# A change to a kernel

A Trainium2 kernel in raw Bass. Each change is traced through the code before it is run; then its result is given, and at the end why.

## The inputs

From the reference program:

~~~python
kernel_name = 'mk_xattn_ffn_d2_seqx_r8_b44a02'
~~~

The reference program's inputs, by name, type and shape:

~~~text
x: float32 [64, 64, 128]
ctx_1024: float32 [64, 64, 128]
mask_1x1xSxS2_ik0: int32 [1, 1, 64, 64]
mask_BxSxS2_ik1: int32 [64, 64, 64]
L0_xattn_w_q: float32 [128, 128]
L0_xattn_w_k: float32 [128, 128]
L0_xattn_w_v: float32 [128, 128]
L0_xattn_w_o: float32 [128, 128]
L0_ffn_w_router: float32 [8, 128]
L0_ffn_w1: float32 [128, 2048]
L0_ffn_w2: float32 [2048, 128]
L1_xattn_wq_kernel: float32 [128, 128]
L1_xattn_wq_bias: float32 [128]
L1_xattn_wk_kernel: float32 [128, 128]
L1_xattn_wk_bias: float32 [128]
L1_xattn_wv_kernel: float32 [128, 128]
L1_xattn_wv_bias: float32 [128]
L1_xattn_wo_kernel: float32 [128, 128]
L1_xattn_wo_bias: float32 [128]
L1_ffn_router_w: float32 [8, 128]
L1_ffn_w1: float32 [8, 128, 512]
L1_ffn_w2: float32 [8, 512, 128]
~~~

## The kernel

This version passes the check below. Parts that the changes do not touch are left out, as marked.

~~~python
import numpy as np
import concourse.bass as bass
from concourse import mybir
from contextlib import ExitStack
F32, F16, BF16 = mybir.dt.float32, mybir.dt.float16, mybir.dt.bfloat16
I32, U32 = mybir.dt.int32, mybir.dt.uint32
ALU, ACT, AX = mybir.AluOpType, mybir.ActivationFunctionType, mybir.AxisListType
B, S, D, H = 64, 64, 128, 16
HD = D // H
P = 128
T = B * S
NT = T // P
SB = 4
ST_TOK = SB * S
STEPS = B // SB
PAIRS = SB // 2
G = 4
HPG = H // G
HP = H // 2
STACK = 4
E = 8
# ... lines 22 to 25 left out
ROW = D + 2
# ... lines 27 to 35 left out
        self.sem, self.per = sem, per
    def after(self, n, k=None):
        return n * self.per + (self.per if k is None else k)
def build(nc, a, out):
    ctx = ExitStack()
    with ctx:
# ... lines 42 to 47 left out
        def signal(name, per=1):
            return Signal(sem(name), per)
# ... lines 50 to 53 left out
        rows = [sb(f"rows{p}", [P, PAIRS, ROW]) for p in range(2)]
        token2 = sb("token2", [P, NT])
# ... lines 56 to 65 left out
        ident_b = cstb[:, 0:P]
# ... lines 67 to 72 left out
        wk = [[sb(f"wk{l}{s}", [P, D], F16) for s in range(2)] for l in range(2)]
        wv = [[sb(f"wv{l}{s}", [P, D], F16) for s in range(2)] for l in range(2)]
        wo = [[sb(f"wo{l}{s}", [P, D], F16) for s in range(2)] for l in range(2)]
        wr = [[sb(f"wr{l}{s}", [P, E], F16) for s in range(2)] for l in range(2)]
        w1 = [[sb(f"w1{l}{s}", [P, E * FF[l]], F16) for s in range(2)] for l in range(2)]
        w2 = [[sb(f"w2{l}{s}", [P, E * FT[l] * D], F16) for s in range(2)] for l in range(2)]
# ... lines 79 to 85 left out
        bias3 = sb("bias3", [3, 3, D], BF16)
# ... lines 87 to 99 left out
        xn = sb("xn", [P, 2, D])
        xn2 = sb("xn2", [P, 2, D])
# ... lines 102 to 111 left out
        nmax = sb("nmax", [P, PAIRS, H])
        nm1 = sb("nm1", [P, PAIRS, H])
        nm3 = sb("nm3", [P, PAIRS, 3, H], BF16)
        nmt = sb("nmt", [3 * H, ST_TOK], BF16)
        p_f = sb("p_f", [P, HP, ST_TOK])
        attn_f = kbd[0][:, :, :, :, :].rearrange("p g b h t -> p (g b h t)").bitcast(F32)[:, 0:8 * D].rearrange("p (n d) -> p n d", d=D)
        cst_f = kbd[1][:, :, :, :, :].rearrange("p g b h t -> p (g b h t)").bitcast(F32)[:, 0:(5 + HP) * P]
        p_rows = p_f[0:3, :, :].rearrange("p h t -> p (h t)").rearrange("p (n d) -> p n d", d=D)
        bias_row, brow_t = p_rows[:, 0:4], p_rows[:, 4:8]
        brow_parts = [p_rows[:, 8:12], p_rows[:, 12:16], p_rows[:, 8:12]]
        p_hi = sb("p_hi", [P, HP, ST_TOK], F16)
        p_lo = sb("p_lo", [P, HP, ST_TOK], F16)
        rden = sb("rden", [P, PAIRS, H])
        o = sb("o", [P, PAIRS, D])
# ... lines 126 to 132 left out
        chosen_f = sb("chosen_f", [P, PAIRS, 2])
        onehot = sb("onehot", [P, PAIRS, 2, E], BF16)
        run = sb("run", [P, E])
        slot_all = sb("slot_all", [P, PAIRS, E])
        slot_one = sb("slot_one", [P, PAIRS, 2, E])
        slot_f = sb("slot_f", [P, PAIRS, 2])
        slot_u = [sb(f"slot_u{p}", [P, PAIRS, 2], U32) for p in range(2)]
# ... lines 140 to 145 left out
        tcmp, tadd = (p_f[:, :, :].rearrange("p h t -> p (h t)")[:, c:c + SLOT_TILES * E].rearrange("p (i e) -> p i e", e=E)
# ... lines 147 to 155 left out
        hf = [p_f[:, 2 * p:2 * p + 2, :].rearrange("p h t -> p (h t)") for p in range(2)]
        h_hi = [p_hi[:, 2 * p:2 * p + 2, :].rearrange("p h t -> p (h t)") for p in range(2)]
        h_lo = [p_lo[:, 2 * p:2 * p + 2, :].rearrange("p h t -> p (h t)") for p in range(2)]
        ys = [p_f[:, 4 + p // 2, (p % 2) * D:(p % 2 + 1) * D] for p in range(FU)]
        dst = sb("dst", [P, FU], U32)
        YT, YB = 4, 3
        yb = [stage[:, p * 2 * YT * D:(p + 1) * 2 * YT * D].rearrange("p (t k d) -> p t k d", k=2, d=D) for p in range(YB)]
        fill = sb("fill", [P, ROW])[:, :]
        W01 = ctx.enter_context(nc.psum_tensor("W01", [P, 1024], F32))
        W = [W01[:, 0:512], W01[:, 512:1024], ps("W2"), ps("W3")]
        SC = [ps(f"SC{i}") for i in range(2)]
        SCT = [ps(f"SCT{i}") for i in range(2)]
# ... lines 168 to 176 left out
        ln1 = signal("ln1", 7)
        rs1 = signal("rs1")
# ... lines 179 to 191 left out
        vl = signal("vl", 2)
        s_mm = signal("s_mm", 4)
        mx = signal("mx", 4)
        nms = signal("nms", 4)
        nt_mm = signal("nt_mm")
        nt_ev = signal("nt_ev")
        st_mm = signal("st_mm", 4)
        ex = signal("ex", 8)
        pl = signal("pl", 4)
        pv_mm = signal("pv_mm")
        pvn = signal("pvn", 4)
        ot_mm = signal("ot_mm")
        ot_hi = signal("ot_hi")
        ot_lo = signal("ot_lo")
        oo_mm = signal("oo_mm")
# ... lines 207 to 214 stand in the diff
        slotted = signal("slotted")
        scattered = signal("scattered", 16 * 2 * PAIRS)
        rt_mm = signal("rt_mm")
        rt_hi = signal("rt_hi")
        rt_lo = signal("rt_lo")
        lg_mm = signal("lg_mm")
        top = signal("top", 4)
        rr_dve = sem("rr_dve")
# ... lines 223 to 257 left out
        def wait_step(eng, sig, l, j, k=None):
            if isinstance(j, int):
                j = min(j, STEPS - 1)
                if l * STEPS + j < 0:
                    return
            eng.wait_ge(sig.sem, sig.after(l * STEPS + j, k))
        def apart(eng):
            eng.sem_inc(passed, 1)
# ... lines 266 to 277 left out
        def in_range(j):
            return not isinstance(j, int) or 0 <= j < STEPS
# ... lines 280 to 282 left out
        def prologue_sync(sp):
# ... lines 284 to 290 left out
            sp.dma_start(stage[:, 2048:4096].rearrange("p (k d) -> p k d", d=D), w_dram[0, "w2"]).then_inc(ld_ffw[1], 16)
# ... lines 292 to 294 left out
            sp.dma_start(stage[:, :].rearrange("p (k d) -> p k d", d=D), w_dram[1, "w2"]).then_inc(ld_ffw[3], 16)
# ... lines 296 to 467 left out
        def between_pool(pool, i):
            if i in (0, STEPS - 1):
# ... lines 470 to 472 left out
                nc.gpsimd.partition_all_reduce(amax[:, cols], amax[:, cols], P, bass.bass_isa.ReduceOp.absmax).then_inc(pre_pool, 1)
        def between_act(act, i):
            n = {2: 0, 3: 1, STEPS + 1: 2, STEPS + 2: 3}.get(i)
            if n is not None:
                w, l, col, src = FFW[n]
                act.wait_ge(pre_dve, mark["ffw_scale", l])
                nc.scalar.activation(w[l][0][:, :], src, ACT.Copy, scale=scl[:, col[l]:col[l] + 1]).then_inc(pre_act, 1)
# ... lines 480 to 483 left out
        def mask1_pe(pe):
            pe.wait_ge(pre_dve, mark["biasn1"])
            for u in range(NT // 8):
                if u >= 2:
                    pe.wait_ge(pre_act, HI_DONE + 4 + u - 1)
                for t in range(8):
                    last = nc.tensor.transpose(W[2 + u % 2][0:S, t * S:(t + 1) * S].bitcast(BF16), biasn1[:, 8 * u + t, :], ident_b)
                last.then_inc(pre_pe, 1)
            pe.wait_ge(pre_act, HI_DONE + 4 + NT // 8)
        def mask1_act(act):
            for u in range(NT // 8):
                act.wait_ge(pre_pe, NT // 4 + 2 + u)
                nc.scalar.activation(biast1[:, u * 1024:(u + 1) * 1024], W[2 + u % 2][0:S, :].bitcast(BF16), ACT.Copy).then_inc(pre_act, 1)
        def prologue_pool(pool):
            absmax = bass.bass_isa.ReduceOp.absmax
            pool.wait_ge(pre_dve, mark["amax"])
            nc.gpsimd.partition_all_reduce(amax[:, :], amax[:, :], P, absmax).then_inc(pre_pool, 1)
        def prologue_act(act):
            c = Chain(act, pre_act)
            act.wait_ge(pre_dve, mark["scales"])
            for u in range(NT // 4):
                act.wait_ge(pre_pe, u + 1)
                c(nc.scalar.activation(ctx_hi[:, u * 512:(u + 1) * 512], W[u % 4][:, :], ACT.Copy, scale=scl[:, CTX:CTX + 1]))
            for w, l, m, col in ATTN_W:
                hi, src = dst_src(w, l, 0, m)
                c(nc.scalar.activation(hi, src, ACT.Copy, scale=scl[:, col[l]:col[l] + 1]))
            for l in range(2):
                c(nc.scalar.activation(wr[l][0][:, :], rt_f[:, l, :], ACT.Copy, scale=scl[:, WR[l]:WR[l] + 1]))
            act.wait_ge(pre_pe, NT // 4 + 1)
            c(nc.scalar.activation(biast0[:, :], W[0][0:S, 0:S // 2].bitcast(BF16), ACT.Copy))
            mark["pre_act"] = c.n
            c.wait()
        def prologue_pe(pe):
            pe.wait_ge(ld["ctx"], 16)
            pe.wait_ge(ld["cst"], 32)
            for u in range(NT // 4):
                if u >= 4:
                    pe.wait_ge(pre_dve, mark["ctx_lo", u - 4])
                for t in range(4):
                    last = nc.tensor.transpose(W[u % 4][:, t * P:(t + 1) * P], ctx_nat[:, 4 * u + t, :], ident)
                last.then_inc(pre_pe, 1)
            pe.wait_ge(pre_dve, mark["biasn0"])
            nc.tensor.transpose(W[0][0:S, 0:S // 2].bitcast(BF16), biasn0[0:S, :], ident_b[0:S, 0:S]).then_inc(pre_pe, 1)
            pe.wait_ge(pre_act, mark["pre_act"])
            pe.wait_ge(pre_dve, mark["pre_dve"])
        def tok(j):
            return j * ST_TOK, j * PAIRS
        LOGITS = slice(ST_TOK, ST_TOK + PAIRS * E)
        RANKS = slice(LOGITS.stop, LOGITS.stop + (PAIRS + 1) * E)
        def attn_pe(pe, l):
            def scores(j, p, u):
# ... lines 535 to 542 left out
                msk = biasn0[:, :] if l == 0 else biasn1[:, j * PAIRS + pair, :]
                nc.tensor.matmul(bank[:, :].rearrange("p (h k) -> p h k", k=S), ident_b,
                                 msk.unsqueeze(1).to_broadcast([P, 8, S]), start=True, stop=True)
                for gl in range(2):
                    g = 2 * hf_ + gl
                    for b2 in range(2):
                        b = 2 * pair + b2
                        last = nc.tensor.matmul(
# ... lines 551 to 553 left out
                last.then_inc(s_mm.sem, 1)
            def transposed_scores(j, p, u):
                bank = SCT[u % 2]
                if u >= 2:
                    wait_step(pe, ex, l, j, 2 * (u - 1))
                else:
                    wait_step(pe, ex, l, j - 1, 2 * (u + 3))
                if u == 0:
                    wait_step(pe, nt_ev, l, j)
                if l == 0:
                    msk = biast0[:, :].unsqueeze(1).to_broadcast([S, 2 * SB, S])
                    o_ = bank[:, :].rearrange("p (r q) -> p r q", q=S)
                else:
                    msk = biast1[:, bass.ds(j * ST_TOK, ST_TOK)].unsqueeze(1).to_broadcast([S, 2, ST_TOK])
                    o_ = bank[:, :].rearrange("p (r q) -> p r q", r=2)
                apart(pe)
                nc.tensor.matmul(o_, dup_b, msk, start=True, stop=True)
                for v in range(2):
                    hp = 2 * u + v
                    g, hh = hp // 2, hp % 2
                    for b in range(SB):
                        nc.tensor.matmul(bank[:, v * ST_TOK + b * S:v * ST_TOK + (b + 1) * S],
                                         kbd[p][:, g, b, 2 * hh:2 * hh + 2].rearrange("p h k -> p (h k)"),
                                         kq[p][:, g, ST_TOK + b * S:ST_TOK + (b + 1) * S], start=False, stop=True,
                                         skip_group_check=True)
                    last = nc.tensor.matmul(bank[:, v * ST_TOK:(v + 1) * ST_TOK], sel_b[:, hp, :], nmt[:, :],
                                            start=False, stop=True, skip_group_check=True)
                last.then_inc(st_mm.sem, 1)
            def weigh(j, p):
                wait_step(pe, pl, l, j)
                wait_step(pe, vl, l, j + 1)
                wait_step(pe, nt_ev, l, j + 1)
                wait_step(pe, rt_lo, l, j - 2)
                for pair in range(PAIRS):
                    for hp in range(HP):
                        o_ = W[pair][:, 0:288].rearrange("p (b w) -> p b w", b=2)[:, :, hp * 18:(hp + 1) * 18]
                        q_ = slice(pair * P, (pair + 1) * P)
                        ph, plo = p_hi[:, hp, q_], p_lo[:, hp, q_]
                        vh_, vl_ = (v_[p][:, 2 * pair:2 * pair + 2, hp].rearrange("p b a c -> p b (a c)") for v_ in (v_hi, v_lo))
                        nc.tensor.matmul(o_, ph, vh_, start=True, stop=False)
                        nc.tensor.matmul(o_, ph, vl_, start=False, stop=False)
                        last = nc.tensor.matmul(o_, plo, vh_, start=False, stop=True)
                last.then_inc(pv_mm.sem, 1)
            def transposes(bank, src, sig, n=2):
                for t in range(n):
                    last = nc.tensor.transpose(bank[:, t * P:(t + 1) * P], src(t), ident)
                last.then_inc(sig.sem, 1)
            def proj(out_, pairs_):
                for k, (lhs, rhs) in enumerate(pairs_):
                    last = nc.tensor.matmul(out_, lhs, rhs, start=(k == 0), stop=(k == len(pairs_) - 1))
                return last
            ones3 = ones_b[0:3, :].unsqueeze(1).to_broadcast([3, 2, P])
            def keys_queries(j):
                c_hi, c_lo = ctx_hi[:, bass.ds(j * ST_TOK, ST_TOK)], ctx_lo[:, bass.ds(j * ST_TOK, ST_TOK)]
                for w, o0, r_hi_, r_lo_, bi in ((wk, 0, c_hi, c_lo, 1), (wq, ST_TOK, x_hi[:, :], x_lo[:, :], 0)):
                    w_hi, w_lo = w[l][0][:, :], w[l][1][:, :]
                    last = proj(W[2][:, o0:o0 + ST_TOK], [(w_hi, r_hi_), (w_hi, r_lo_), (w_lo, r_hi_)])
                    if l == 1:
                        last = nc.tensor.matmul(W[2][:, o0:o0 + ST_TOK].rearrange("p (a b) -> p a b", a=2),
                                                bias3[:, bi, :], ones3, start=False, stop=True, skip_group_check=True)
                last.then_inc(kq_mm.sem, 1)
            def stack(j, g):
                if g == 0:
                    wait_step(pe, kq_lo, l, j)
                if g >= 2:
                    wait_step(pe, sk_ev, l, j, g - 1)
                elif g == 1:
                    wait_step(pe, xr, l, j - 3)
                    wait_step(pe, top, l, j - 4)
                    wait_step(pe, ranked, l, j - 5, 2)
                for w in range(2):
                    o_ = W[2 + g % 2][:, w * ST_TOK:(w + 1) * ST_TOK]
                    last = proj(o_, [(pick[:, 2 * w + s_, g].rearrange("p k x -> p (k x)"), nat[:, s_, w * ST_TOK:(w + 1) * ST_TOK])
                                     for s_ in range(2)])
                last.then_inc(sk_mm.sem, 1)
# ... lines 629 to 662 stand in the diff
                    for b in range(SB):
# ... lines 664 to 671 stand in the diff
                    transposes(W[2], lambda t: xn[:, t, :], xt_mm)
                if in_range(i):
                    scores(i, p, 0)
                    scores(i, p, 1)
                if in_range(i - 1):
                    transposed_scores(i - 1, q, 3)
                if in_range(i):
                    scores(i, p, 2)
                if in_range(i):
                    wait_step(pe, sk_ev, l, i)
                else:
                    wait_step(pe, xr, l, i - 3)
                    wait_step(pe, top, l, i - 4)
                    wait_step(pe, ranked, l, i - 5, 2)
                if in_range(i - 4):
                    wait_step(pe, hot, l, i - 4)
                    for t, parts in enumerate(([(upper_b, 0)], [(upper_b, 1), (ones_b, 0)], [(ones_b, 0), (ones_b, 1)])):
                        last = proj(W[3][:, RANKS.start + t * E:RANKS.start + (t + 1) * E],
                                    [(m_, onehot[:, t2, k, :]) for m_, t2 in parts for k in range(2)])
                    last.then_inc(rank_mm.sem, 1)
                if in_range(i - 3):
                    wait_step(pe, rt_lo, l, i - 3)
                    for t in range(2):
                        h_, l_ = r_hi[:, t * P:(t + 1) * P], r_lo[:, t * P:(t + 1) * P]
                        last = proj(W[3][:, LOGITS.start + t * E:LOGITS.start + (t + 1) * E], [(h_, wr[l][0][:, :]), (h_, wr[l][1][:, :]), (l_, wr[l][0][:, :])])
                    last.then_inc(lg_mm.sem, 1)
                if in_range(i - 2):
                    wait_step(pe, ot_lo, l, i - 2)
                    for t in range(2):
                        h_, l_ = o_hi[:, t * P:(t + 1) * P], o_lo[:, t * P:(t + 1) * P]
                        last = proj(W[3][:, t * D:(t + 1) * D], [(h_, wo[l][0][:, :]), (h_, wo[l][1][:, :]), (l_, wo[l][0][:, :])])
                        if l == 1:
                            last = nc.tensor.matmul(W[3][:, t * D:(t + 1) * D], ones_b[0:3, :], bias3[:, 2, :], start=False, stop=True,
                                                    skip_group_check=True)
                    last.then_inc(oo_mm.sem, 1)
                if in_range(i):
                    scores(i, p, 3)
# ... lines 709 to 714 stand in the diff
            keys_queries(0)
            steps(pe, body)
        def attn_act(act, l):
            def exponentials(j, g):
                wait_step(act, st_mm, l, j, g + 1)
                if g == 0:
                    wait_step(act, pv_mm, l, j - 1)
                wait_step(act, pl, l, j - 1, g + 1)
                src = SCT[g % 2][:, :].rearrange("p (h q) -> p h q", h=2)
                nc.scalar.activation(p_f[:, 2 * g:2 * g + 2, :], src, ACT.Exp, scale=der[:, l, ESC:ESC + 1]).then_inc(ex.sem, 1)
                nc.scalar.activation(p_hi[:, 2 * g:2 * g + 2, :], src, ACT.Exp, scale=der[:, l, ESC:ESC + 1]).then_inc(ex.sem, 1)
            def stack(j, p, g):
                wait_step(act, sk_mm, l, j, g + 1)
                if g == 0:
                    wait_step(act, st_mm, l, j - 2)
                nc.scalar.activation(kq[p][:, g, :], W[2 + g % 2][:, :], ACT.Copy).then_inc(sk_ev.sem, 1)
            def last_head(j, p, g):
                wait_step(act, sk_ev, l, j, g + 2)
                nc.scalar.activation(kbd[p][:, g:g + 2, :, 3, :], kq[p][:, g:g + 2, 0:ST_TOK].rearrange("p g (b k) -> p g b k", k=S), ACT.Copy,
                                     scale=headmask[:, 3:4]).then_inc(kb_a.sem, 1)
            def context_twice(j):
                wait_step(act, v_mm, l, j - 1)
                for cd, c_ in ((cd_hi, ctx_hi), (cd_lo, ctx_lo)):
                    src = c_[:, bass.ds(j * ST_TOK, ST_TOK)].rearrange("p (b k) -> p b k", k=S)
                    nc.scalar.activation(cd[:, :, :, :], src.unsqueeze(2).to_broadcast([P, SB, 2, S]), ACT.Copy).then_inc(cdup.sem, 1)
            def keys_queries(j):
                wait_step(act, kq_mm, l, j)
                wait_step(act, sk_mm, l, j - 1)
                nc.scalar.activation(nat[:, 0, :], W[2][:, :], ACT.Copy, scale=DOWN).then_inc(kq_hi.sem, 1)
            def x_halves(j):
                wait_step(act, xt_mm, l, j)
# ... lines 746 to 778 stand in the diff
                    x_halves(i + 1)
                if in_range(i):
                    wait_step(act, v_mm, l, i)
                    wait_step(act, pv_mm, l, i - 2)
                    for h2 in range(2):
                        hs = slice(h2 * S, (h2 + 1) * S)
                        src = W[0][hs, :].rearrange("p (b h a c) -> p (b h) a c", b=SB, a=2, c=HD)[:, :, h2, :]
                        nc.scalar.activation(v_hi[p][hs].rearrange("p b h a c -> p (b h) a c")[:, :, h2, 0:HD], src, ACT.Copy,
                                             scale=DOWN).then_inc(vh.sem, 1)
                if in_range(i - 1):
# ... lines 789 to 796 stand in the diff
                apart(dve)
                for t in range(2):
                    nc.vector.bn_stats(stat[:, which, t, :], src(t)).then_inc(sig.sem, 1)
                for t in range(2):
                    dve.wait_ge(sig.sem, sig.after(l * STEPS + j, t + 1))
                    apart(dve)
                    nc.vector.bn_aggr(mv[:, which, t, :], stat[:, which, t, :]).then_inc(sig.sem, 1)
                dve.wait_ge(sig.sem, sig.after(l * STEPS + j, 4))
                nc.vector.tensor_scalar(ve[:, which, :], mv[:, which, :, 1], 1e-5, None, ALU.add).then_inc(sig.sem, 1)
            def norm(sig, rsig, which, src, dst_, l_, j):
                wait_step(dve, rsig, l, j)
                for t in range(2):
                    nc.vector.tensor_scalar(dst_(t), src(t), mv[:, which, t, 0:1], rs[:, which, t:t + 1],
                                            ALU.subtract, ALU.mult).then_inc(sig.sem, 1)
            def ln1_stats(j):
                stats(ln1, 0, lambda t: x[:, j * PAIRS + t, :], l, j)
            def ln1_norm(j):
                wait_step(dve, xt_mm, l, j - 1)
                norm(ln1, rs1, 0, lambda t: x[:, j * PAIRS + t, :], lambda t: xn[:, t, :], l, j)
            def lo_of(out_, in0, s_, in1, sig, op0=ALU.mult):
                nc.vector.scalar_tensor_tensor(out=out_, in0=in0, scalar=s_, in1=in1, op0=op0, op1=ALU.subtract).then_inc(sig.sem, 1)
# ... lines 818 to 830 left out
            def sums(j):
                wait_step(dve, pv_mm, l, j)
                for b2 in range(2):
                    nc.vector.reciprocal(rden[rows_of[b2], :, :], num[b2][:, :, :, HD]).then_inc(pvn.sem, 1)
            def outputs(j, b2):
# ... lines 836 to 838 left out
                nc.vector.tensor_tensor(o[rows_of[b2], :, :].rearrange("p r (h c) -> p r h c", c=HD), num[b2][:, :, :, 0:HD],
                                        rden[rows_of[b2], :, :].unsqueeze(3).to_broadcast([S, PAIRS, H, HD]), ALU.mult).then_inc(pvn.sem, 1)
            rk = W[3][:, RANKS].rearrange("p (t e) -> p t e", e=E)
            num = [W01[b2 * S:(b2 + 1) * S, :].rearrange("p (r w) -> p r w", r=PAIRS)[:, :, b2 * 144:(b2 + 1) * 144]
# ... lines 843 to 847 left out
            def body(i, p):
                if in_range(i - 3):
                    j = i - 3
                    wait_step(dve, rt_mm, l, j - 1)
                    wait_step(dve, kept, l, j - 1)
                    norm(ln2, rs2, 1, lambda t: x[:, j * PAIRS + t, :], lambda t: xn2[:, t, :], l, j)
                if in_range(i + 1):
                    ln1_stats(i + 1)
                if in_range(i - 2):
                    wait_step(dve, ot_hi, l, i - 2)
                    lo_of(o_lo[:, :], W[0][:, 0:ST_TOK], bv_col[:, l:l + 1], o_hi[:, :], ot_lo, ALU.add)
                if in_range(i):
                    heads_apart(i, p, 0)
                if in_range(i - 4):
                    wait_step(dve, chosen, l, i - 4)
                    wait_step(dve, rank_mm, l, i - 5)
                    nc.vector.tensor_tensor(onehot[:, :, :, :].rearrange("p t k e -> p (t k) e"),
                                            iota8.unsqueeze(1).to_broadcast([P, 2 * PAIRS, E]),
                                            chosen_f[:, :, :].rearrange("p t k -> p (t k)").unsqueeze(2).to_broadcast([P, 2 * PAIRS, E]),
# ... lines 867 to 879 left out
                if in_range(i):
                    wait_step(dve, vh, l, i)
                    for h2 in range(2):
# ... lines 883 to 885 left out
                        lo_of(lo, src, DOWN, hi, vl)
                if in_range(i):
# ... lines 888 to 891 left out
                    wait_step(dve, nt_mm, l, j - 1)
                    nc.vector.tensor_copy(nm3[:, :, 0, :], nmax[:, :, :]).then_inc(nms.sem, 1)
                    wait_step(dve, nms, l, j, 1)
                    nc.vector.tensor_tensor(nm1[:, :, :], nmax[:, :, :], nm3[:, :, 0, :], ALU.subtract).then_inc(nms.sem, 1)
                    wait_step(dve, nms, l, j, 2)
                    nc.vector.tensor_copy(nm3[:, :, 1, :], nm1[:, :, :]).then_inc(nms.sem, 1)
                    wait_step(dve, nms, l, j, 3)
                    nc.vector.tensor_tensor(nm3[:, :, 2, :], nm1[:, :, :], nm3[:, :, 1, :], ALU.subtract).then_inc(nms.sem, 1)
                if in_range(i + 1):
                    keys_queries(i + 1)
                if in_range(i - 2):
                    j = i - 2
                    wait_step(dve, oo_mm, l, j)
                    xj = x[:, bass.ds(j * PAIRS, 2), :].rearrange("p t d -> p (t d)")
                    nc.vector.scalar_tensor_tensor(out=xj, in0=W[3][:, 0:ST_TOK], scalar=der[:, l, OSC:OSC + 1], in1=xj,
# ... lines 907 to 912 stand in the diff
                    wait_step(dve, oo_mm, l, i - 2)
                    wait_step(dve, chosen, l, j - 1)
                    for t in range(2):
                        apart(dve)
                        nc.vector.max(top8[:, t, :], W[3][:, LOGITS.start + t * E:LOGITS.start + (t + 1) * E]).then_inc(top.sem, 1)
                    for t in range(2):
                        wait_step(dve, top, l, j, t + 1)
                        apart(dve)
# ... lines 921 to 943 stand in the diff
                    wait_step(dve, ranked, l, i - 4, 3)
                    nc.vector.tensor_reduce(slot_f[:, :, :].rearrange("p t k -> p (t k)"), slot_one[:, :, :, :].rearrange("p t k e -> p (t k) e"),
# ... lines 946 to 951 stand in the diff
            nc.vector.tensor_copy(run[:, :], base8).then_inc(run_set, 1)
            dve.wait_ge(run_set, l + 1)
            if l:
                dve.wait_ge(comb, 1)
            ln1_stats(0)
            ln1_norm(0)
            if l:
                dve.wait_ge(comb, NCH)
            x_halves(0)
            keys_queries(0)
            steps(dve, body, (lambda i: between_dve(dve, pre, i)) if l == 0 else None)
        def attn_pool(pool, l):
            def power(which, lsig, rsig, j):
# ... lines 965 to 996 stand in the diff
                    j = i - 3
                    wait_step(pool, top, l, j)
                    wait_step(pool, hot, l, j - 1)
                    apart(pool)
                    nc.gpsimd.tensor_copy(chosen_f[:, :, :], top8i[:, :, 0:2]).then_inc(chosen.sem, 1)
                    nc.gpsimd.tensor_copy(lg8[:, bass.ds(j * PAIRS, 2), :], top8[:, :, :]).then_inc(chosen.sem, 1)
                    wait_step(pool, chosen, l, j, 1)
# ... lines 1004 to 1013 stand in the diff
            def step(ins):
                c(ins)
                c.wait()
            ve_ = nc.vector
            bc = lambda v: v.to_broadcast([P, NT, E])
            step(ve_.tensor_tensor(cnt[:, 0, :], run[:, :], base8, ALU.subtract))
            step(ve_.tensor_copy(run_i[:, :], run[:, :]))
            mark["route_counts", l] = c.n
            step(ve_.tensor_scalar(cnt_i[:, :], cnt[:, 0, :], P - 1.0, None, ALU.add))
            step(ve_.tensor_scalar(cnt_i[:, :], cnt_i[:, :], 7, None, ALU.arith_shift_right))
            step(ve_.tensor_copy(cnt[:, 1, :], cnt_i[:, :]))
            for r_, s_ in enumerate((1, 2, 4)):
                a_, b_ = cnt[:, 1 + r_, :], cnt[:, 2 + r_, :]
                step(ve_.tensor_copy(b_[:, 0:s_], a_[:, 0:s_]))
                step(ve_.tensor_tensor(b_[:, s_:], a_[:, s_:], a_[:, 0:E - s_], ALU.add))
            incl = cnt[:, 4, :]
            step(ve_.tensor_scalar(cnt[:, 5, :], cnt[:, 1, :], -float(P), float(CAP), ALU.mult, ALU.add))
            step(ve_.tensor_tensor(tcmp, iotat.unsqueeze(2).to_broadcast([P, SLOT_TILES, E]),
                                   incl.unsqueeze(1).to_broadcast([P, SLOT_TILES, E]), ALU.is_ge))
            step(ve_.tensor_reduce(texp[:, :], tcmp[:, :, 0:E - 1], AX.X, ALU.add))
            step(ve_.tensor_copy(texp_i[:, :], texp[:, :]))
            step(ve_.tensor_tensor(tadd, tcmp, cnt[:, 5, :].unsqueeze(1).to_broadcast([P, SLOT_TILES, E]), ALU.mult))
            step(ve_.tensor_reduce(first[:, :], tadd, AX.X, ALU.add))
            step(ve_.scalar_tensor_tensor(out=first[:, :], in0=iotat, scalar=float(P), in1=first[:, :], op0=ALU.mult, op1=ALU.add))
# ... lines 1038 to 1042 left out
            wait_step(dve, chosen, l, STEPS - 1)
            step(ve_.tensor_tensor(ra, lg8[:, :, :], bc(lg8[:, :, 0:1]), ALU.subtract))
            mark["route_exp", l] = c.n
            dve.wait_ge(rr_act, l + 1)
            step(ve_.tensor_reduce(rsm[:, 0, :], rb, AX.X, ALU.add))
            step(ve_.tensor_tensor(rsm[:, 1, :], rb[:, :, 0], rb[:, :, 1], ALU.add))
            if l == 1:
                step(ve_.scalar_tensor_tensor(out=rsm[:, 1, :], in0=rsm[:, 0, :], scalar=1e-9, in1=rsm[:, 1, :], op0=ALU.mult, op1=ALU.add))
# ... lines 1051 to 1058 left out
        def tiles(eng, body, before=None):
# ... lines 1060 to 1079 left out
        def expert_sync(sp, l, row_regs):
            sp.wait_ge(rr_dve, mark["route_counts", l])
            sp.load(row_regs, run_i[0:1, :])
            for e in range(E):
                row = sp.snap(row_regs[e], min_val=e * CAP, max_val=e * CAP + T)
                sp.dma_start(slots_dram[l][bass.ds(row, P), :], fill).then_inc(spared, 16)
            sp.wait_ge(rr_dve, mark["route_texp", l])
            wait_step(sp, scattered, l, STEPS - 1)
# ... lines 1088 to 1090 left out
            def load_rows(i):
                if isinstance(i, int) and i == SLOT_TILES:
                    return
                sp.load(row_regs, first_i[0:1, bass.ds(i, FU)])
                for k in range(FU):
                    row[k] = sp.snap(row_regs[k], min_val=0, max_val=SPARE_TILE)
            def body(i, u):
# ... lines 1098 to 1101 left out
                sp.dma_start(xs[u][:, :], slots_dram[l][bass.ds(row[u], P), :]).then_inc(xs_ld[u], 16)
# ... lines 1103 to 1106 left out
        def expert_pe(pe, l, expert_regs):
# ... lines 1108 to 1113 left out
            def load_experts(i):
                lo = 0 if isinstance(i, int) and i == 0 else -LAG_D
                hi = 0 if isinstance(i, int) and i == SLOT_TILES else FU
                pe.load(expert_regs[lo + LAG_D:hi + LAG_D], texp_i[0:1, bass.ds(i + lo, hi - lo)])
                for k in range(lo, hi):
                    expert[k] = pe.snap(expert_regs[k + LAG_D], min_val=0, max_val=E - 1)
            def body(i, u):
                p, q = u % 2, 1 - u % 2
                if in_tiles(i):
                    pe.wait_ge(xs_ld[u], (i // FU + 1 + l * (SLOT_TILES // FU)) * 16)
                    nc.tensor.transpose(W[p][:, 0:P], xs[u][:, 0:D], ident).then_inc(f_mm.sem, 1)
                if in_tiles(i - 1):
# ... lines 1126 to 1128 left out
                    for h in range(ft):
                        whi, wlo = (w1[l][s][:, bass.ds(e * n1 + h * P, P)] for s in range(2))
                        for k, (lh, r) in enumerate(((whi, xs_hi[q]), (whi, xs_lo[q]), (wlo, xs_hi[q]))):
                            last = nc.tensor.matmul(SC[q][:, h * P:(h + 1) * P], lh, r[:, :], start=(k == 0), stop=(k == 2))
                    last.then_inc(fu_mm.sem, 1)
                if in_tiles(i - LAG_D):
# ... lines 1135 to 1139 left out
                    for h in range(ft):
                        vhi, vlo = (w2[l][s][:, bass.ds(e * (ft * D) + h * D, D)] for s in range(2))
                        hh, hl = h_hi[p][:, h * P:(h + 1) * P], h_lo[p][:, h * P:(h + 1) * P]
                        for k, (lh, r) in enumerate(((hh, vhi), (hl, vhi), (hh, vlo))):
                            last = nc.tensor.matmul(SCT[p][:, 0:D], lh, r, start=(h == 0 and k == 0), stop=(h == ft - 1 and k == 2))
                    last.then_inc(fd_mm.sem, 1)
            tiles(pe, body, load_experts)
        def expert_act(act, l):
# ... lines 1148 to 1151 left out
            def body(i, u):
# ... lines 1153 to 1158 left out
                if in_tiles(i - LAG_Y):
# ... lines 1160 to 1162 left out
                    nc.scalar.activation(ys[v], SCT[q][:, 0:D], ACT.Copy, scale=der[:, l, YSC:YSC + 1]).then_inc(fy.sem, 1)
                if in_tiles(i):
                    wt(act, f_mm, l, i)
                    wt(act, fu_mm, l, i, back=2)
                    nc.scalar.activation(xs_hi[p][:, :], W[p][:, 0:P], ACT.Copy, scale=LN_UP).then_inc(fx_hi.sem, 1)
            tiles(act, body)
        def expert_dve(dve, l):
# ... lines 1170 to 1174 left out
            def body(i, u):
# ... lines 1176 to 1181 left out
                if in_tiles(i):
                    dve.wait_ge(xs_ld[u], (i // FU + 1 + l * (SLOT_TILES // FU)) * 16)
                    wait_sent(dve, l, i, u)
                    nc.vector.scalar_tensor_tensor(out=dst[:, u:u + 1], in0=xs[u][:, D + 1:D + 2], scalar=texp[:, bass.ds(i, 1)],
                                                   in1=xs[u][:, D:D + 1], op0=ALU.not_equal, op1=ALU.add).then_inc(fdst.sem, 1)
                if in_tiles(i - LAG_H):
                    j = i - LAG_H
                    wt(dve, fh_hi, l, j)
                    nc.vector.scalar_tensor_tensor(out=h_lo[q][:, 0:FF[l]], in0=hf[q][:, 0:FF[l]], scalar=der[:, l, HS:HS + 1],
                                                   in1=h_hi[q][:, 0:FF[l]], op0=ALU.mult, op1=ALU.subtract).then_inc(fh_lo.sem, 1)
                if in_tiles(i):
                    wt(dve, fx_hi, l, i)
                    wt(dve, fu_mm, l, i, back=2)
                    nc.vector.scalar_tensor_tensor(out=xs_lo[p][:, :], in0=W[p][:, 0:P], scalar=LN_UP, in1=xs_hi[p][:, :],
                                                   op0=ALU.mult, op1=ALU.subtract).then_inc(fx_lo.sem, 1)
# ... lines 1197 to 1216 left out
        def combine_dve(dve, l):
            for m in range(l * NCH, (l + 1) * NCH):
                dve.wait_ge(y_ld[m % YB], 16 * (m // YB + 1))
                for t in range(YT):
                    n = (m - l * NCH) * YT + t
                    nc.vector.scalar_tensor_tensor(out=x[:, n, :], in0=yb[m % YB][:, t, 0, :], scalar=gate[:, 0, n:n + 1],
                                                   in1=x[:, n, :], op0=ALU.mult, op1=ALU.add).then_inc(added1, 1)
        def combine_act(act, l):
            act.wait_ge(rr_dve, mark["route_gate", l])
            for m in range(l * NCH, (l + 1) * NCH):
                act.wait_ge(y_ld[m % YB], 16 * (m // YB + 1))
                for t in range(YT):
                    n = (m - l * NCH) * YT + t
                    y2 = yb[m % YB][:, t, 1, :]
                    nc.scalar.activation(y2, y2, ACT.Copy, scale=gate[:, 1, n:n + 1]).then_inc(weighed2, 1)
        def combine_pool(pool, l):
            for m in range(l * NCH, (l + 1) * NCH):
# ... lines 1234 to 1236 left out
                nc.gpsimd.tensor_tensor(x[:, n:n + YT, :], x[:, n:n + YT, :], yb[m % YB][:, :, 1, :], ALU.add).then_inc(comb, 1)
        block = ctx.enter_context(nc.Block())
        @block.vector
        def _(dve):
# ... lines 1241 to 1243 left out
            for l in range(2):
                attn_dve(dve, l, pre)
                wait_step(dve, ranked, l, STEPS - 1)
# ... lines 1247 to 1342 left out
~~~

## The check

Each version is built for the chip and then run in the instruction-level simulator with its race detector on. The run must end, and the outputs must be finite and agree with the reference within bounds. A version can fail by a data race, a semaphore race, a deadlock, NaN or inf, wrong values, a read of memory that it has not written, or a refusal by the build. The simulator fills memory that was never written with NaN and refuses most reads of bytes that still belong to an earlier tile. The race detector takes semaphore waits and drains, with what follows from them, as order. Queue order serves between TensorE's matmuls and transposes, except in the row-tile case below; on another engine it does not order a compute instruction's write after an earlier compute instruction's read, whatever the distance. It also counts as data races, when nothing orders them, two engines on one PSUM bank and 32-partition quadrant, reads included; two matmuls from different row tiles of one tiling mode into one bank and quadrant; and two Pool instructions in which different Q7 cores both read or both write the same 16 partitions, the cores being counted from each operand's start partition. A wait on an engine's compute instruction covers its earlier compute instructions. Most reads of SBUF or PSUM bytes last written under another tensor's name are refused, padding included.

## Change 1, to the kernel above

~~~diff
--- before.py
+++ after.py
@@ -207,8 +207,8 @@
         xr = signal("xr")
         ln2 = signal("ln2", 7)
         rs2 = signal("rs2")
-        kept = signal("kept", 2)
-        chosen = signal("chosen", 3)
+        kept = signal("kept")
+        chosen = signal("chosen", 4)
         hot = signal("hot")
         rank_mm = signal("rank_mm")
         ranked = signal("ranked", 4)
@@ -629,34 +629,28 @@
             def body(i, p):
                 q = 1 - p
                 if in_range(i - 1):
-                    wait_step(pe, nms, l, i - 1)
-                    wait_step(pe, vl, l, i - 1)
-                    apart(pe)
-                    for t in range(2):
-                        last = nc.tensor.transpose(W[0][0:3 * H, t * S:(t + 1) * S].bitcast(BF16),
-                                                   nm3[:, t].rearrange("p s h -> p (s h)"), ident_b)
-                    last.then_inc(nt_mm.sem, 1)
-                if in_range(i - 2):
-                    weigh(i - 2, p)
-                if in_range(i - 1):
                     transposed_scores(i - 1, q, 0)
                 if in_range(i):
                     stack(i, 0)
                     stack(i, 1)
                 if in_range(i - 2):
+                    weigh(i - 2, p)
+                if in_range(i):
+                    stack(i, 2)
+                    stack(i, 3)
+                if in_range(i - 1):
+                    transposed_scores(i - 1, q, 1)
+                if in_range(i - 2):
                     wait_step(pe, pvn, l, i - 2)
                     transposes(W[0], lambda t: o[:, t, :], ot_mm)
-                if in_range(i - 1):
-                    transposed_scores(i - 1, q, 1)
                 if in_range(i - 3):
                     wait_step(pe, ln2, l, i - 3)
                     wait_step(pe, pvn, l, i - 2)
                     if not in_range(i - 2):
                         wait_step(pe, rt_lo, l, i - 4)
                     transposes(W[1], lambda t: xn2[:, t, :], rt_mm)
-                if in_range(i):
-                    stack(i, 2)
-                    stack(i, 3)
+                if in_range(i - 1):
+                    transposed_scores(i - 1, q, 2)
                 if in_range(i):
                     wait_step(pe, ot_lo, l, i - 2)
                     wait_step(pe, cdup, l, i)
@@ -664,8 +658,6 @@
                         c_hi, c_lo = (c_[:, b].rearrange("p r k -> p (r k)") for c_ in (cd_hi, cd_lo))
                         last = proj(W[0][:, b * D:(b + 1) * D], [(c_hi, wv[l][0][:, :]), (c_hi, wv[l][1][:, :]), (c_lo, wv[l][0][:, :])])
                     last.then_inc(v_mm.sem, 1)
-                if in_range(i - 1):
-                    transposed_scores(i - 1, q, 2)
                 if in_range(i + 1):
                     wait_step(pe, ln1, l, i + 1)
                     wait_step(pe, sk_ev, l, i, 3)
@@ -709,6 +701,14 @@
                 if in_range(i + 1):
                     wait_step(pe, xt_lo, l, i + 1)
                     keys_queries(i + 1)
+                if in_range(i):
+                    wait_step(pe, nms, l, i)
+                    wait_step(pe, vl, l, i)
+                    apart(pe)
+                    for t in range(2):
+                        last = nc.tensor.transpose(W[0][0:3 * H, t * S:(t + 1) * S].bitcast(BF16),
+                                                   nm3[:, t].rearrange("p s h -> p (s h)"), ident_b)
+                    last.then_inc(nt_mm.sem, 1)
             wait_step(pe, ln1, l, 0)
             transposes(W[2], lambda t: xn[:, t, :], xt_mm)
             wait_step(pe, xt_lo, l, 0)
@@ -746,33 +746,27 @@
                 wait_step(act, kq_mm, l, j - 1)
                 nc.scalar.activation(x_hi[:, :], W[2][:, 0:ST_TOK], ACT.Copy, scale=LN_UP).then_inc(xt_hi.sem, 1)
             def body(i, p):
-                if in_range(i - 1):
-                    wait_step(act, nt_mm, l, i - 1)
-                    wait_step(act, st_mm, l, i - 2)
-                    nc.scalar.activation(nmt[:, :], W[0][0:3 * H, 0:P].bitcast(BF16), ACT.Copy).then_inc(nt_ev.sem, 1)
-                if in_range(i):
-                    context_twice(i)
+                if in_range(i):
+                    stack(i, p, 0)
+                    stack(i, p, 1)
                 if in_range(i - 1):
                     exponentials(i - 1, 0)
                 if in_range(i):
-                    stack(i, p, 0)
-                    stack(i, p, 1)
+                    last_head(i, p, 0)
+                    stack(i, p, 2)
+                    stack(i, p, 3)
                 if in_range(i - 2):
                     wait_step(act, ot_mm, l, i - 2)
                     wait_step(act, oo_mm, l, i - 3)
                     nc.scalar.activation(o_hi[:, :], W[0][:, 0:ST_TOK], ACT.Identity, bias=bv_col[:, l:l + 1]).then_inc(ot_hi.sem, 1)
                 if in_range(i):
-                    last_head(i, p, 0)
+                    last_head(i, p, 2)
                 if in_range(i - 1):
                     exponentials(i - 1, 1)
                 if in_range(i - 3):
                     wait_step(act, rt_mm, l, i - 3)
                     wait_step(act, lg_mm, l, i - 4)
                     nc.scalar.activation(r_hi[:, :], W[1][:, 0:ST_TOK], ACT.Copy, scale=LN_UP).then_inc(rt_hi.sem, 1)
-                if in_range(i):
-                    stack(i, p, 2)
-                    stack(i, p, 3)
-                    last_head(i, p, 2)
                 if in_range(i - 1):
                     exponentials(i - 1, 2)
                 if in_range(i + 1):
@@ -789,8 +783,15 @@
                     exponentials(i - 1, 3)
                 if in_range(i + 1):
                     keys_queries(i + 1)
+                if in_range(i):
+                    wait_step(act, nt_mm, l, i)
+                    wait_step(act, st_mm, l, i - 1)
+                    nc.scalar.activation(nmt[:, :], W[0][0:3 * H, 0:P].bitcast(BF16), ACT.Copy).then_inc(nt_ev.sem, 1)
+                if in_range(i + 1):
+                    context_twice(i + 1)
             x_halves(0)
             keys_queries(0)
+            context_twice(0)
             steps(act, body, (lambda i: between_act(act, i)) if l == 0 else None)
         def attn_dve(dve, l, pre):
             def stats(sig, which, src, l_, j):
@@ -907,6 +908,16 @@
                                                    op0=ALU.mult, op1=ALU.add).then_inc(xr.sem, 1)
                     wait_step(dve, xr, l, j)
                     stats(ln2, 1, lambda t: x[:, j * PAIRS + t, :], l, j)
+                if in_range(i - 4):
+                    j = i - 4
+                    wait_step(dve, rank_mm, l, j)
+                    if in_range(i - 2):
+                        wait_step(dve, oo_mm, l, i - 2)
+                    elif in_range(i - 3):
+                        wait_step(dve, lg_mm, l, i - 3)
+                    wait_step(dve, ranked, l, j - 1)
+                    nc.vector.tensor_tensor(slot_all[:, :, :], rk[:, 0:PAIRS, :], run[:, :].unsqueeze(1).to_broadcast([P, PAIRS, E]),
+                                            ALU.add).then_inc(ranked.sem, 1)
                 if in_range(i - 3):
                     j = i - 3
                     wait_step(dve, lg_mm, l, j)
@@ -921,23 +932,13 @@
                         nc.vector.max_index(top8i[:, t, :], top8[:, t, :], W[3][:, LOGITS.start + t * E:LOGITS.start + (t + 1) * E]).then_inc(top.sem, 1)
                 if in_range(i - 4):
                     j = i - 4
-                    wait_step(dve, rank_mm, l, j)
-                    if in_range(i - 2):
-                        wait_step(dve, oo_mm, l, i - 2)
-                    elif in_range(i - 3):
-                        wait_step(dve, lg_mm, l, i - 3)
-                    wait_step(dve, ranked, l, j - 1)
-                    nc.vector.tensor_tensor(slot_all[:, :, :], rk[:, 0:PAIRS, :], run[:, :].unsqueeze(1).to_broadcast([P, PAIRS, E]),
-                                            ALU.add).then_inc(ranked.sem, 1)
-                if in_range(i - 1):
-                    sums(i - 1)
-                if in_range(i - 4):
-                    j = i - 4
                     wait_step(dve, ranked, l, j, 1)
                     nc.vector.tensor_tensor(run[:, :], run[:, :], rk[:, PAIRS, :], ALU.add).then_inc(ranked.sem, 1)
                     wait_step(dve, slotted, l, j - 1)
                     nc.vector.tensor_tensor(slot_one[:, :, :, :], onehot[:, :, :, :], slot_all[:, :, :].unsqueeze(2).to_broadcast([P, PAIRS, 2, E]),
                                             ALU.mult).then_inc(ranked.sem, 1)
+                if in_range(i - 1):
+                    sums(i - 1)
                 if in_range(i - 1):
                     outputs(i - 1, 0)
                 if in_range(i - 4):
@@ -946,6 +947,10 @@
                                             AX.X, ALU.add).then_inc(ranked.sem, 1)
                 if in_range(i - 1):
                     outputs(i - 1, 1)
+                if in_range(i - 3):
+                    wait_step(dve, ln2, l, i - 3)
+                    wait_step(dve, scattered, l, i - 5)
+                    nc.vector.tensor_copy(rows[1 - p][:, :, 0:D], xn2[:, :, :]).then_inc(kept.sem, 1)
             if l:
                 wait_step(dve, ranked, 0, STEPS - 1)
                 dve.wait_ge(rr_dve, mark["route_texp", 0])
@@ -965,32 +970,35 @@
                 wait_step(pool, lsig, l, j, 5)
                 nc.gpsimd.tensor_tensor(rs[:, which, :], ve[:, which, :], half[:, :], ALU.pow).then_inc(rsig.sem, 1)
             def body(i, p):
-                if in_range(i + 1):
-                    power(0, ln1, rs1, i + 1)
                 def send(t):
                     for k in range(2):
                         pool.indirect_dma_start(slots_dram[l], bass.IndirectOffsetOnAxis(ap=slot_u[1 - p][:, t, k:k + 1], axis=0),
                                                 rows[1 - p][:, t, :], None).then_inc(scattered.sem, 16)
-                for u in range(4):
-                    if in_range(i - 1):
-                        j = i - 1
-                        if u == 0:
-                            wait_step(pool, pv_mm, l, j - 1)
-                        wait_step(pool, ex, l, j, 2 * u + 2)
-                        nc.gpsimd.tensor_tensor(p_lo[:, 2 * u:2 * u + 2, :], p_f[:, 2 * u:2 * u + 2, :],
-                                                p_hi[:, 2 * u:2 * u + 2, :], ALU.subtract).then_inc(pl.sem, 1)
-                    if u == 0 and in_range(i - 5):
-                        j = i - 5
-                        wait_step(pool, ranked, l, j)
-                        apart(pool)
-                        nc.gpsimd.tensor_copy(slot_u[1 - p][:, :, :], slot_f[:, :, :]).then_inc(slotted.sem, 1)
-                        wait_step(pool, kept, l, j)
-                        wait_step(pool, chosen, l, j)
-                        wait_step(pool, slotted, l, j)
-                        apart(pool)
-                        send(0)
-                    if u == 1 and in_range(i - 5):
-                        send(1)
+                def low(j, u):
+                    if u == 0:
+                        wait_step(pool, pv_mm, l, j - 1)
+                    wait_step(pool, ex, l, j, 2 * u + 2)
+                    nc.gpsimd.tensor_tensor(p_lo[:, 2 * u:2 * u + 2, :], p_f[:, 2 * u:2 * u + 2, :],
+                                            p_hi[:, 2 * u:2 * u + 2, :], ALU.subtract).then_inc(pl.sem, 1)
+                if in_range(i - 5):
+                    j = i - 5
+                    wait_step(pool, ranked, l, j)
+                    apart(pool)
+                    nc.gpsimd.tensor_copy(slot_u[1 - p][:, :, :], slot_f[:, :, :]).then_inc(slotted.sem, 1)
+                    wait_step(pool, kept, l, j)
+                    wait_step(pool, chosen, l, j)
+                    wait_step(pool, slotted, l, j)
+                    apart(pool)
+                    send(0)
+                if in_range(i + 1):
+                    power(0, ln1, rs1, i + 1)
+                if in_range(i - 1):
+                    low(i - 1, 0)
+                if in_range(i - 5):
+                    send(1)
+                if in_range(i - 1):
+                    for u in range(1, 4):
+                        low(i - 1, u)
                 if in_range(i - 2):
                     power(1, ln2, rs2, i - 2)
                 if in_range(i - 3):
@@ -1004,10 +1012,7 @@
                     wait_step(pool, scattered, l, j - 2)
                     apart(pool)
                     nc.gpsimd.tensor_copy(rows[1 - p][:, :, D + 1], chosen_f[:, :, 0]).then_inc(chosen.sem, 1)
-                    wait_step(pool, ln2, l, j)
-                    apart(pool)
-                    nc.gpsimd.tensor_copy(rows[1 - p][:, :, 0:D], xn2[:, :, :]).then_inc(kept.sem, 1)
-                    nc.gpsimd.tensor_copy(rows[1 - p][:, :, D], token2[:, bass.ds(j * PAIRS, PAIRS)]).then_inc(kept.sem, 1)
+                    nc.gpsimd.tensor_copy(rows[1 - p][:, :, D], token2[:, bass.ds(j * PAIRS, PAIRS)]).then_inc(chosen.sem, 1)
             power(0, ln1, rs1, 0)
             steps(pool, body, (lambda i: between_pool(pool, i)) if l == 0 else None)
         def route_dve(dve, l, c, pre):
~~~

### Trace

1. The hunks in order.
 - Signals: `kept` goes from 2 to 1 per step, `chosen` from 3 to 4.
 - PE body: the `nm3` transposes (W[0] partitions 0-47, `nt_mm`) move from the start of trip i+1 to the end of trip i; `weigh` follows stacks 0 and 1; stacks 2 and 3 and `transposed_scores` 1 and 2 shift (W[2], W[3], SCT).
 - ACT body: the `nmt` copy and `context_twice` move to the end; stacks come first; `last_head` moves up; `context_twice(0)` enters the prologue.
 - DVE body: `slot_all` goes before `top`, `sums` after `slot_one`; a copy of `xn2` into `rows` is added.
 - Pool body: sends come first; the `xn2` copy is removed; the token copy now signals `chosen`.

2. Counts. `chosen` is now incremented by the `chosen_f`, `lg8`, column D+1 and column D copies: 4, matching `signal("chosen", 4)`. The one partial wait, `wait_step(pool, chosen, l, j, 1)`, still follows the first copy. `kept` has one increment, on DVE: 1. After step 0 the full waits are 4 and 1. Counts close.

3. Does the new DVE copy overwrite a row still being sent? At trip i it writes `rows[1 - p][:, :, 0:D]` for step i-3; the previous user of that parity is step i-5, sent in Pool's same trip. The line `wait_step(dve, scattered, l, i - 5)` covers it. At i=5 this waits for step 0, value 64. Could step i-4's increments meet that count? Pool sends i-4 in trip i+1, after its own trip-i wait `wait_step(pool, scattered, l, j - 2)` with j-2 = i-5, so no. The last copy, at i=18, waits for step 13; step 14 is sent at i=19, after Pool's wait at i=18. In layer 1 at i=3, the index -2 becomes layer 0's step 14, of the same parity. Closed.

4. Who wrote the source? `norm` fills `xn2` at the start of trip i with the sixth and seventh `ln2` increments, and `wait_step(dve, ln2, l, i - 3)` asks for all seven. Later `ln2` increments (step i-2 stats) come from the same DVE queue, and the aggregate waits inside `stats` already count past them. The next overwrite of `xn2` waits `kept` j-1 and `rt_mm` j-1. The send waits `kept`, `chosen` and `slotted`. DVE columns 0-127 and Pool columns 128 and 129 are disjoint bytes; ACT and DVE already fill interleaved `kbd` slices similarly. All operands are SBUF, full-partition and F32, hence legal.

5. Pool neighbours. The D+1 and D copies are now adjacent without `apart`. Both start at partition 0, so core k serves the same 16 partitions in each, and the bytes differ. `slot_u[1 - p]` at trip i was last read by send i-7; Pool waited for `scattered` i-7 in trip i-2. At i=20 that wait is at i=18, for step 13. Closed.

6. W[0] around the moved transposes. At the end of trip i they wait `nms` i and `vl` i; the `vl` instructions themselves follow `vh`, so ACT and DVE have both finished reading v. ACT reads after `nt_mm` i. The next writer, `weigh(i-1)` in trip i+1, waits `nt_ev` i, `vl` i and `rt_lo` i-3. At i=17, `weigh(15)` asks for step 16, which clamps to 15. The `nmt` overwrite waits `st_mm` i-1, finished in PE trip i; `nm3`'s overwrite waits `nt_mm` j-1. No collision there.

7. Does `stack(i, 1)` before `weigh(i-2)` form a cycle? It waits `xr` i-3, `top` i-4 and `ranked` i-5 count 2, all DVE trip i-1. DVE's `sums(i-2)` in that trip waits `pv_mm` i-2, which PE gives only after `stack(i, 1)`. The old order placed `sums` before the `run` add, which would have stalled here. The new order has `slot_all`, `top`, `run` add and `slot_one`, then `sums`. `slot_one` waits `slotted` i-6, from the start of Pool trip i-1, which needs `ranked` i-6 from DVE trip i-2. No cycle.

8. ACT against PE. ACT: stack 0, 1, exponentials 0 (needs `st_mm` 1 and `pv_mm` i-2), stack 2, 3. PE: scores 0, stack 0, 1, `weigh`, stack 2 (needs `sk_ev` 1), stack 3 (needs `sk_ev` 2). Then ts1 needs the previous step's `ex` 8, ts2 needs `ex` 2 and ts3 needs `ex` 4; ACT issues exponentials 0, 1, 2 ahead of those needs. `weigh(i-2)` needs `pl` i-2, from Pool trip i-1. Closed.

9. End of trip: PE waits `nms` i after `keys_queries(i+1)`. DVE issues `nms` before its own `keys_queries`, and PE's `kq_mm` does not depend on anything behind `nms`. ACT does `keys_queries(i+1)`, then waits `nt_mm` i. The DVE `xr` block needs `oo_mm` i-2, earlier on PE. At i=0 all guards for older steps are skipped. The inner waits of `scores`, `heads_apart` and `x_halves` are left out; their calls keep their relative order, except that `last_head(2)` comes earlier, after stacks 2 and 3 as its `sk_ev` 4 demands.

10. `slot_all` before `top` on W[3]: it keeps `rank_mm` and waits `oo_mm` i-2, or `lg_mm` i-3 in the tail, so PE's writes to that bank are over. PE's next W[3] write, `stack(i+1, 1)`, waits `xr` i-2, `top` i-3 and `ranked` i-4 count 2; those are the last DVE reads of W[3]. In the tail the `else` branch asks for the same. Is the run read safe? `ranked` j-1 in full precedes it.

11. `context_twice(i+1)` waits `v_mm` i before overwriting `cd_hi` and `cd_lo`. The prologue call follows ACT's `kq_mm` 0 wait, and PE waited for the DVE prologue before that matmul, so `ctx_lo` is written. In layer 1 it waits layer 0's `v_mm` 15.

12. `power(0)` moved behind send(0) needs `ln1` i+1 from the start of DVE trip i. That trip needs `kept` i-4, set after `scattered` i-6, sent in Pool trip i-1. No loop.

13. Weighing: no fault stands. The riskiest new access is DVE's write into `rows[1 - p]` beside the scatter, closed by `wait_step(dve, scattered, l, i - 5)`; next is the PE order, closed by moving `sums` behind the `run` add. The forecast is a pass, with residual doubt in the omitted waits.

Verdict before the run: it passes the check (chance of passing: 83 in 100).

### Result

The version passed the check.

## Why change 1 passed

A near version deadlocked:

~~~text
DeadlockException: Deadlock detected!
simulate(): machine quiescent with 18 timeline(s) still parked — deadlock:
  Core 0: DVE waits for PE, PE waits for DVE.
  The program has branches, so an instruction said to be still to come may never run.
  Core 0: DVE is stuck at I-648 (Reciprocal, kernel.py:835): pv_mm (Sem142) is 3 and must be >= 4. PE I-7926 (Matmult, kernel.py:595) would add 1, but comes 53 instructions after I-7871, where P
~~~

From that version to this one:

~~~diff
--- before.py
+++ after.py
@@ -909,4 +909,14 @@
                     wait_step(dve, xr, l, j)
                     stats(ln2, 1, lambda t: x[:, j * PAIRS + t, :], l, j)
+                if in_range(i - 4):
+                    j = i - 4
+                    wait_step(dve, rank_mm, l, j)
+                    if in_range(i - 2):
+                        wait_step(dve, oo_mm, l, i - 2)
+                    elif in_range(i - 3):
+                        wait_step(dve, lg_mm, l, i - 3)
+                    wait_step(dve, ranked, l, j - 1)
+                    nc.vector.tensor_tensor(slot_all[:, :, :], rk[:, 0:PAIRS, :], run[:, :].unsqueeze(1).to_broadcast([P, PAIRS, E]),
+                                            ALU.add).then_inc(ranked.sem, 1)
                 if in_range(i - 3):
                     j = i - 3
@@ -923,16 +933,4 @@
                 if in_range(i - 4):
                     j = i - 4
-                    wait_step(dve, rank_mm, l, j)
-                    if in_range(i - 2):
-                        wait_step(dve, oo_mm, l, i - 2)
-                    elif in_range(i - 3):
-                        wait_step(dve, lg_mm, l, i - 3)
-                    wait_step(dve, ranked, l, j - 1)
-                    nc.vector.tensor_tensor(slot_all[:, :, :], rk[:, 0:PAIRS, :], run[:, :].unsqueeze(1).to_broadcast([P, PAIRS, E]),
-                                            ALU.add).then_inc(ranked.sem, 1)
-                if in_range(i - 1):
-                    sums(i - 1)
-                if in_range(i - 4):
-                    j = i - 4
                     wait_step(dve, ranked, l, j, 1)
                     nc.vector.tensor_tensor(run[:, :], run[:, :], rk[:, PAIRS, :], ALU.add).then_inc(ranked.sem, 1)
@@ -940,4 +938,6 @@
                     nc.vector.tensor_tensor(slot_one[:, :, :, :], onehot[:, :, :, :], slot_all[:, :, :].unsqueeze(2).to_broadcast([P, PAIRS, 2, E]),
                                             ALU.mult).then_inc(ranked.sem, 1)
+                if in_range(i - 1):
+                    sums(i - 1)
                 if in_range(i - 1):
                     outputs(i - 1, 0)
~~~

The riskiest spot is the new PE order: `stack(i, 1)` now precedes `weigh(i-2)`, and `weigh` is what increments `pv_mm`. The stack waits `wait_step(pe, ranked, l, j - 5, 2)`, whose second count is DVE's `run` add of trip i-1. In that same DVE trip, `sums(i - 1)` waits `pv_mm` for step i-2.

The near version kept `sums` before the `run` add. In DVE trip 4 `sums(3)` needs `pv_mm` at 4. The message says exactly this: the Reciprocal is stuck with `pv_mm` at 3 and "must be >= 4". The missing increment is `weigh(3)` in PE trip 5. It lies behind `stack(5, 1)`, which asks for `ranked` of step 0, count 2, an add that sits behind the blocked `sums`. The message is cut off before naming PE's wait, so that stack is the likely place.

This version puts the `run` add and `slot_one` first, then `sums`, so count 2 does not depend on `pv_mm` of the same trip. The first count, `slot_all`, still comes before the add that waits for it.

The rule comes from the code and the message: a queue held on a wait issues nothing behind it, so two queues must not each hold the other's increment behind their own wait. Whether the order is safe on a chip is not run.

The trace in hindsight. Step 7 decided it: it found the `stack(i, 1)` wait on `ranked`, `sums` waiting on `pv_mm`, and the stall under the old order, which the near version's run confirms.

Step 8 is false in "PE: scores 0, stack 0, 1": the call there is `transposed_scores(i - 1, q, 0)`; `scores(i, p, 0)` comes later, after `transposed_scores(i - 1, q, 2)`. Its "exponentials 0, 1, 2" is also inexact: the three needs it lists are met by the previous step's exponentials 3 and by exponentials 0 and 1. Step 1 is inexact in "sends come first": only `send(0)` does, and `send(1)` follows `low(i - 1, 0)`.

Step 9 is false in "except that `last_head(2)` comes earlier": `last_head(i, p, 0)` also moved, from after the `o_hi` activation to before it.

Step 13 ranked the `rows` write first; the PE order proved the sharper risk. Steps 4 and 9 leaned on left-out lines (`kbd` fills in `heads_apart`, inner waits of `scores`); the pass settles those for this simulator run only.

To carry over. When a change moves a producer behind another wait on one queue, find which engine supplies that wait and check that its supplying instruction does not sit behind a wait on the moved producer's own signal.
